# A change to a kernel

A Trainium2 kernel in raw Bass. Each change is traced through the code before it is run; then its result is given, and at the end why.

## The inputs

From the reference program:

~~~python
kernel_name = 'mk_adj_resnorm_d2_adj_r2_546a28'
_drawn_inputs = setup_inputs
def setup_inputs(seed: int=0):
    np.random.seed(seed)
    _w = jnp.asarray
    def _rec_inputs():
        import jax
        import jax.numpy as jnp
        _gk = jax.random.key(seed)
        x = -0.0004776 + 1.001 * jax.random.normal(jax.random.fold_in(_gk, 1), (1354, 512), jnp.float32)
        _a = jax.random.bernoulli(jax.random.fold_in(_gk, 2), 0.00295421, (1354, 1354))
        _a = jnp.logical_or(_a, jnp.eye(1354, dtype=bool))
        _af = _a.astype(jnp.float32)
        adj = _af
        return (x, adj)
    x, adj = _rec_inputs()
    def _L0_gnn_setup():
        import jax, jax.numpy as jnp
        import numpy as np
        N, H, E, HEADS = (1500, 512, 10000, 8)
        DK = H // HEADS
        key = jax.random.key(seed)
        k1, k2, k3, k4 = jax.random.split(key, 4)
        inst_feature = jax.random.normal(k1, (N, H), dtype=jnp.float32)
        rel_pair_index = jax.random.randint(k2, (E, 2), 0, N, dtype=jnp.int64)
        agg = jnp.zeros((N, N), dtype=jnp.float32)
        agg = agg.at[rel_pair_index[:, 0], rel_pair_index[:, 1]].set(1.0)
        agg = agg.at[jnp.arange(N), jnp.arange(N)].set(1.0)
        std = float(np.sqrt(2.0 / (H + DK)))
        Wq = jax.random.normal(k3, (H, H), dtype=jnp.float32) * std
        Wk = jax.random.normal(k4, (H, H), dtype=jnp.float32) * std
        bq = jnp.zeros((H,), dtype=jnp.float32)
        bk = jnp.zeros((H,), dtype=jnp.float32)
        return {'inst_feature': inst_feature, 'aggregator_matrix': agg, 'rel_pair_index': rel_pair_index, 'Wq': Wq, 'bq': bq, 'Wk': Wk, 'bk': bk}
    _L0_gnn_all = _L0_gnn_setup()
    _L0_gnn_in = {k: v for k, v in _L0_gnn_all.items() if k in ('rel_pair_index', 'Wq', 'bq', 'Wk', 'bk')}
    del _L0_gnn_all
    def _L1_gnn_setup():
        import jax, jax.numpy as jnp
        import numpy as np
        N = 4096
        IN_FEATURES = 512
        OUT_FEATURES = 512
        key = jax.random.key(seed)
        k_x, k_adj, k_w, k_b = jax.random.split(key, 4)
        x = jax.random.normal(k_x, (N, IN_FEATURES), dtype=jnp.float32)
        adj = jax.random.uniform(k_adj, (N, N), dtype=jnp.float32)
        stdv = 1.0 / np.sqrt(OUT_FEATURES)
        weight = jax.random.uniform(k_w, (IN_FEATURES, OUT_FEATURES), dtype=jnp.float32, minval=-stdv, maxval=stdv)
        bias = jax.random.uniform(k_b, (OUT_FEATURES,), dtype=jnp.float32, minval=-stdv, maxval=stdv)
        return {'x': x, 'adj': adj, 'weight': weight, 'bias': bias}
    _L1_gnn_all = _L1_gnn_setup()
    _L1_gnn_in = {k: v for k, v in _L1_gnn_all.items() if k in ('weight', 'bias')}
    del _L1_gnn_all
    return {'x': x, 'adj': adj, 'L0_gnn_rel_pair_index': _L0_gnn_in['rel_pair_index'], 'L0_gnn_Wq': _L0_gnn_in['Wq'], 'L0_gnn_bq': _L0_gnn_in['bq'], 'L0_gnn_Wk': _L0_gnn_in['Wk'], 'L0_gnn_bk': _L0_gnn_in['bk'], 'L1_gnn_weight': _L1_gnn_in['weight'], 'L1_gnn_bias': _L1_gnn_in['bias']}
def setup_inputs(seed=0):
    import zlib
    import numpy as np
    out = dict(_drawn_inputs(seed))
    spreads = {'L0_gnn_bq': (0.0, 2.0), 'L0_gnn_bk': (0.0, 2.0)}
    factors = {'L0_gnn_Wq': 40.394, 'L0_gnn_Wk': 46.139, 'L1_gnn_bias': 3.95}
    for name, (base, spread) in spreads.items():
        noise = np.random.default_rng([zlib.crc32(name.encode()), seed]).standard_normal(out[name].shape)
        drawn = base * np.exp(spread * noise) if base else spread * noise
        out[name] = jnp.asarray(drawn.astype(out[name].dtype))
    for name, factor in factors.items():
        out[name] = (out[name] * factor).astype(out[name].dtype)
    return out
~~~

## The kernel

This version passes the check below. Parts that the changes do not touch are left out, as marked.

~~~python
import numpy as np
import concourse.bass as bass
from concourse import mybir
from contextlib import ExitStack
N = 1354
H = 512
E = 10000
HEADS = 8
DK = H // HEADS
P = 128
T = (N + P - 1) // P
LAST = N - (T - 1) * P
NP = T * P
KF = H // P
EP = P
EC = -(-E // EP)
SLOTS = 64
TOP = 8
# ... lines 19 to 27 left out
CASTS_AFTER = {0: (4,), 1: (5,), 2: (6,), 3: (7, 8), 4: (9,), 5: (10,)}
LOOKS_IN = {8: (0, 1, 2, 3), 9: (4, 5, 6, 7)}
LOOK_AT = (0, 3, 6, 9)
# ... lines 31 to 36 stand in the diff
LAST_PARTS = ((0, 320), (320, H))
OUTS = 6
EARLY = 2
RING = 3
YS = 4
GW = H + 2
XS = 64.0
WS = 256.0
# ... lines 45 to 49 left out
FAR = 4096.0
GONE = -1e30
def resnorm_graph(nc, x, adj, pairs, pairs_left, b_qk, w1, b1, adj_t, adj_cols, wq_t, wk_t, adj_diag, out):
    f32, f16, bf16, i32 = mybir.dt.float32, mybir.dt.float16, mybir.dt.bfloat16, mybir.dt.int32
    i16, u8 = mybir.dt.int16, mybir.dt.uint8
    ALU, ACT, AX = mybir.AluOpType, mybir.ActivationFunctionType, mybir.AxisListType
    width = [P] * (T - 1) + [LAST]
    with ExitStack() as ctx:
        def sb(name, shape, dt=f32):
            return ctx.enter_context(nc.sbuf_tensor(name, shape, dt))
        def sem(name):
            return ctx.enter_context(nc.semaphore(name))
# ... lines 62 to 67 stand in the diff
        x_sb = sb("x_sb", [P, T, H])
        xs = sb("xs", [P, 2, T, H], f16)
        x1s = sb("x1s", [P, 2, T, H], f16)
        adjT = sb("adjT", [P, T, NP], f16)
# ... lines 72 to 78 stand in the diff
        whl = sb("whl", [P, 2, KF, H], f16)
        bias_col = sb("bias_col", [P, 2, KF])
        bias_q = sb("bias_q", [P, KF])
        xd = sb("xd", [P, 2, H])
        y = sb("y", [P, 2, H])
# ... lines 84 to 87 left out
        onehot = sb("onehot", [P, P * TOP], f16)
        stackL = sb("stackL", [P, NP], f16)
        bit_eye = sb("bit_eye", [P, T, WP + 1], f16)
        fold_eye = sb("fold_eye", [P, WP], f16)
# ... lines 92 to 98 stand in the diff
        below16 = sb("below16", [P, P], f16)
        slot_of = sb("slot_of", [P, P], f16)
        slot_no = sb("slot_no", [P, P, TOP], f16)
        earlier = sb("earlier", [P, SLOTS])
        col_no = sb("col_no", [P, NP], f16)
# ... lines 104 to 106 left out
        ed_i = sb("ed_i", [P, EC, 2], i32)
# ... lines 108 to 144 left out
        total = sb("total", [P, 1])
# ... lines 146 to 148 left out
        slot = sb("slot", [P, 16])
        slot_i = sb("slot_i", [P, 2], i32)
        count_i = sb("count_i", [P, 1], i32)
        raw = wraw[:, :]
        at = 0
# ... lines 154 to 159 left out
        subs16 = spread.bitcast(f16)
        spread_bf = spread.bitcast(bf16).rearrange("p (a h g) -> p a h g", a=2, h=HEADS)
        vsame16 = vsame.bitcast(f16)[:, 0:P]
        head_of = take(2)
        gsub, q, kk, dx1 = map(take, (GW, H, H, H))
        xsT, xoT, kT_slots = (take(KF * SLOTS) for _ in range(3))
        xsT, xoT = (a.bitcast(f16).rearrange("p (a n) -> p a n", a=2) for a in (xsT, xoT))
        qk = take(KF * P).rearrange("p (k two g) -> p k two g", k=KF, two=2)
        score = take(HEADS * EXTRA).rearrange("p (h g) -> p h g", h=HEADS)
# ... lines 169 to 175 stand in the diff
        d_prob, d_share = flat_stage[:, 0:N], flat_stage[:, N:2 * N]
        d_shareT = flat_stage[:, 2 * N:2 * N + NP].rearrange("p (k i) -> p k i", k=T)
        d_xT, d_qT = y[:, 0, :], y[:, 1, :]
        d_x1, d_y = xd[:, 0, :], xd[:, 1, :]
        x32 = xs[:, :, :, :].rearrange("p a t h -> p (a t h)").bitcast(f32).rearrange("p (t h) -> p t h", t=T)
        kT = x1s[:, :, :, :].rearrange("p a t h -> p (a t h)").bitcast(f32).rearrange("p (k i) -> p k i", k=KF)
# ... lines 182 to 184 left out
        tr = [ctx.enter_context(nc.psum_tensor(f"tr{i}", [P, 512], f32)) for i in range(3)]
# ... lines 186 to 188 left out
        edges_loaded, left_loaded, w1_loaded, wq_loaded, wk_loaded, bias_loaded = map(sem, ("edges_loaded", "left_loaded", "w1_loaded", "wq_loaded", "wk_loaded", "bias_loaded"))
        x_loaded = [sem(f"x_loaded{i}") for i in range(4)]
        adj_loaded = [sem(f"adj_loaded{i}") for i in range(RING)]
        diag_loaded, counts_stored, idx_ready, edges_looked_up = map(sem, ("diag_loaded", "counts_stored", "idx_ready", "edges_looked_up"))
        row_stored, col_stored, row_spread, col_spread = map(sem, ("row_stored", "col_stored", "row_spread", "col_spread"))
        y_stored = [sem(f"y_stored{i}") for i in range(YS)]
        pad_zeroed, consts, slot_consts, late_consts, bit_eye_ready = map(sem, ("pad_zeroed", "consts", "slot_consts", "late_consts", "bit_eye_ready"))
        dve_step, pool_step, edges_split = map(sem, ("dve_step", "pool_step", "edges_split"))
        x_hi, x_lo, w1_hi, w1_lo = map(sem, ("x_hi", "x_lo", "w1_hi", "w1_lo"))
        first_cast, adj_cast, words_done, words_folded, table_ready = map(sem, ("first_cast", "adj_cast", "words_done", "words_folded", "table_ready"))
        first_loaded = [sem(f"first_loaded{i}") for i in range(len(FIRST_PARTS))]
        hot_ready, looked, picked, selected = map(sem, ("hot_ready", "looked", "picked", "selected"))
        sums_done, coefs_ready = map(sem, ("sums_done", "coefs_ready"))
        y_ready, stats_ready, x1_ready, x1_hi, x1_lo = map(sem, ("y_ready", "stats_ready", "x1_ready", "x1_hi", "x1_lo"))
        mix_done, mix_hi, mix_lo, keys_ready, dots_done = map(sem, ("mix_done", "mix_hi", "mix_lo", "keys_ready", "dots_done"))
        moments_ready, root_ready, slot_moments, slot_root = map(sem, ("moments_ready", "root_ready", "slot_moments", "slot_root"))
        top_ready, top_found, flags_ready, numbered, many_ready, many_counted, onehot_ready, compacted = map(sem, ("top_ready", "top_found", "flags_ready", "numbered", "many_ready", "many_counted", "onehot_ready", "compacted"))
        count_ready = sem("count_ready")
        slot_idx_ready, xsub_in, xobj_in, gsub_in = map(sem, ("slot_idx_ready", "xsub_in", "xobj_in", "gsub_in"))
        spread_ready, subs_spread, same_ready = map(sem, ("spread_ready", "subs_spread", "same_ready"))
# ... lines 209 to 217 stand in the diff
        general_in, rows_in, general_step, early_read = map(sem, ("general_in", "rows_in", "general_step", "early_read"))
        turn = sem("turn")
        out_stored = [sem(f"out_stored{i}") for i in range(4)]
        last_stored = [sem(f"last_stored{i}") for i in range(2)]
        block = ctx.enter_context(nc.Block())
        def rows(ap2d, t):
            return ap2d[t * P:t * P + width[t], :]
        KEYS = 1
        KEY_TURNS = 5
        ROWS = KEYS + T * KEY_TURNS
        HEAD_TURNS = 4
        TAIL = 5 + HEADS * HEAD_TURNS
        ROW_TURNS = TAIL + 9
        HALVES = ROWS + T * ROW_TURNS
        MIX = HALVES + 1
        MIX_TURNS = 2
        FINISHED = MIX + KF * MIX_TURNS
# ... lines 235 to 241 stand in the diff
            for t in range(T):
                sp.dma_start(x32[0:width[t], t, :], rows(x, t)).then_inc(general_in, 16)
            sp.wait_ge(map_clear, 1)
            for t in range(T):
                sp.dma_start(rows(live_map, t), d_adj[0:width[t]]).then_inc(map_zeroed, 16)
            sp.wait_ge(map_marked, 16 * EC)
            for t in range(T):
                sp.wait_ge(turn, ROWS + t * ROW_TURNS)
                sp.dma_start(d_adj[0:width[t]], rows(adj, t)).then_inc(rows_in, 16)
                sp.dma_start(d_live[0:width[t]], rows(live_map, t)).then_inc(rows_in, 16)
            sp.wait_ge(turn, FINISHED)
        def general_pool(pool):
            pool.wait_ge(map_idx_ready, 1)
            pool.wait_ge(map_zeroed, 16 * T)
            for c in range(EC):
                nc.gpsimd.indirect_dma_start(
                    out=live_flat, out_offset=bass.IndirectOffsetOnAxis(ap=ed_idx[0:EP, c:c + 1], axis=0),
                    in_=ones[0:EP, 0:1], in_offset=None, bounds_check=N * N - 1, oob_is_err=False).then_inc(map_marked, 16)
                pool.wait_ge(map_marked, 16 * (c + 1))
            pool.wait_ge(turn, FINISHED)
        def general_pe(pe):
            mm = nc.tensor.matmul
            with pe.Fori(0, T) as t:
                at = KEYS + t * KEY_TURNS
                pe.wait_ge(turn, at + 1)
# ... lines 267 to 275 left out
            with pe.Fori(0, T) as t:
                at = ROWS + t * ROW_TURNS
# ... lines 278 to 312 left out
        def general_act(act):
            A = nc.scalar
            with act.Fori(0, T) as t:
                at = KEYS + t * KEY_TURNS
# ... lines 317 to 322 left out
            with act.Fori(0, T) as t:
                at = ROWS + t * ROW_TURNS
# ... lines 325 to 330 left out
                for h in range(HEADS):
                    act.wait_ge(turn, at + 5 + HEAD_TURNS * h + 2)
                    A.activation(d_prob, d_score, ACT.Exp, bias=d_s[:, 4:5], accum_out=d_s[:, 7:8])
                    A.activation(d_s[:, 8:10], d_s[:, 5:7], ACT.Exp).then_inc(turn, 1)
                act.wait_ge(turn, at + TAIL + 2)
# ... lines 336 to 339 left out
                act.wait_ge(turn, at + TAIL + 5)
                A.activation(d_st[:, 10:11], d_st[:, 7:8], ACT.Sqrt, bias=eps[:]).then_inc(turn, 1)
                act.wait_ge(turn, at + TAIL + 7)
                A.activation(d_x1, d_y, ACT.Identity, bias=d_st[:, 9:10], scale=d_st[:, 8:9]).then_inc(turn, 1)
            act.wait_ge(turn, FINISHED)
        def general_dve(dve):
# ... lines 346 to 349 left out
            def step(ins):
                nonlocal k
                k += 1
                ins.then_inc(general_step, 1)
                dve.wait_ge(general_step, base + k)
# ... lines 355 to 360 stand in the diff
            V.memset(d_adj, 0.0).then_inc(map_clear, 1)
            V.memset(d_live, 0.0).then_inc(turn, 1)
            dve.wait_ge(general_in, 16 * T)
            done = k
            with dve.Fori(0, T) as t:
                at = KEYS + t * KEY_TURNS
                dve.wait_ge(turn, at)
                V.tensor_copy(d_x, x32[:, bass.ds(t, 1), :].rearrange("p o h -> p (o h)")).then_inc(turn, 1)
            s = d_s
            with dve.Fori(0, T) as t:
                base = done + t * ROW_STEPS
                k = 0
                at = ROWS + t * ROW_TURNS
                dve.wait_ge(turn, at)
# ... lines 375 to 385 left out
                for h in range(HEADS):
# ... lines 387 to 401 left out
                    if h == 0:
                        ins = V.tensor_scalar(d_share, d_prob, s[:, 14:15], None, ALU.mult)
                    else:
                        ins = V.scalar_tensor_tensor(d_share, d_prob, s[:, 14:15], d_share, ALU.mult, ALU.add)
# ... lines 406 to 429 left out
            V.memset(mix[:, :, :, N:NP], 0.0).then_inc(turn, 1)
            with dve.Fori(0, KF) as f:
                base = done + T * (ROW_STEPS + 2) + f * 3
                k = 0
                at = MIX + f * MIX_TURNS
                dve.wait_ge(turn, at + 1)
                for b, (i, j) in enumerate(SPANS):
                    high = mix[:, 0, bass.ds(f, 1), i:j].rearrange("p o i -> p (o i)")
                    low = mix[:, 1, bass.ds(f, 1), i:j].rearrange("p o i -> p (o i)")
# ... lines 439 to 444 left out
        def last_bank(half):
            return (out_bank(T - 1), tr[0])[half]
        def sum_bank(i):
            return (acc[0], acc[1], tr[2])[i % 3]
        def mix_bank(u):
# ... lines 450 to 455 stand in the diff
        def _(sp):
            sp.dma_start(ed_i[:], pairs.rearrange("(p c) two -> p c two", p=EP)).then_inc(edges_loaded, 16)
            for g, (a, b) in enumerate(FIRST_PARTS):
                sp.dma_start(stage[:, 0:2, a * P:b * P],
                             adj_t[0:2].rearrange("t p c -> p t c")[:, :, a * P:b * P]).then_inc(first_loaded[g], 16)
                if g < 3:
                    sp.dma_start(x_sb[:, a:b, :], x[a * P:b * P, :].rearrange("(t p) h -> p t h", p=P)).then_inc(x_loaded[g], 16)
            sp.dma_start(x_sb[:, T - 2, :], rows(x, T - 2)).then_inc(x_loaded[3], 16)
            sp.dma_start(x_sb[0:64, T - 1, :], x[(T - 1) * P:(T - 1) * P + 64, :]).then_inc(x_loaded[3], 16)
            sp.wait_ge(pad_zeroed, 1)
            sp.dma_start(x_sb[64:LAST, T - 1, :], x[(T - 1) * P + 64:N, :]).then_inc(x_loaded[3], 16)
            def load_adj(t):
                if t >= RING + 2:
                    sp.wait_ge(adj_cast, t - RING - 1)
# ... lines 470 to 488 left out
            sp.dma_start(bias_col[:, :, :], b_qk).then_inc(bias_loaded, 16)
            sp.wait_ge(adj_cast, T - 2)
# ... lines 491 to 498 stand in the diff
                sp.wait_ge(z_normed, n + 1)
                sp.dma_start(rows(out, t), y4(n)[0:width[t]]).then_inc(out_stored[n % 4], 16)
            sp.wait_ge(z_normed, T)
            sp.wait_ge(z_half_normed, 1)
            sp.dma_start(rows(out, OUT_ORDER[-1])[0:64, :], y4(T - 1)[0:64, :]).then_inc(last_stored[0], 16)
            for b in range(4):
                sp.wait_ge(out_stored[b], 16 * len(range(b, T - 1, 4)))
            for half in range(2):
                sp.wait_ge(last_stored[half], 16)
        @block.gpsimd
        def _(pool):
            nc.gpsimd.memset(x_sb[64:P, T - 1, :], 0.0).then_inc(pad_zeroed, 1)
# ... lines 511 to 513 left out
            nc.gpsimd.memset(ones[:], 1.0).then_inc(pool_step, 1)
# ... lines 515 to 530 left out
            nc.gpsimd.memset(earlier[:], 1.0).then_inc(late_consts, 1)
            for half in range(2):
                pool.wait_ge(late_consts, 1 + half)
                part = earlier[64 * half:64 * half + 64, :]
                nc.gpsimd.affine_select(out=part, in_=part, compare_op=ALU.is_gt, fill=0.0,
                                        base=0, pattern=[[-1, SLOTS]], channel_multiplier=1).then_inc(late_consts, 1)
            pool.wait_ge(late_consts, 3)
            nc.gpsimd.iota(col_no[:], pattern=[[1, NP]], base=0, channel_multiplier=0,
                           allow_small_or_imprecise_dtypes=True).then_inc(late_consts, 1)
            pool.wait_ge(idx_ready, 1)
            for c in range(LOOKED):
# ... lines 542 to 547 stand in the diff
                    out=found[0:EP, c:c + 1], out_offset=None, in_=adj_flat,
                    in_offset=bass.IndirectOffsetOnAxis(ap=top_i[0:EP, 3, c:c + 1], axis=0)).then_inc(top_found, 16)
            pool.wait_ge(slot_idx_ready, 1)
            nc.gpsimd.indirect_dma_start(
                out=xobj, out_offset=None, in_=x,
                in_offset=bass.IndirectOffsetOnAxis(ap=slot_i[:, 1:2], axis=0)).then_inc(xobj_in, 16)
            nc.gpsimd.indirect_dma_start(
                out=xsub, out_offset=None, in_=x,
                in_offset=bass.IndirectOffsetOnAxis(ap=slot_i[:, 0:1], axis=0)).then_inc(xsub_in, 16)
# ... lines 557 to 559 left out
            nc.gpsimd.indirect_dma_start(
                out=gsub, out_offset=None, in_=sums_dram,
                in_offset=bass.IndirectOffsetOnAxis(ap=slot_i[:, 0:1], axis=0)).then_inc(gsub_in, 16)
# ... lines 563 to 574 stand in the diff
        def _(act):
            def cast_adj(t):
                act.wait_ge(adj_loaded[t % RING], 16 * (t // RING + (t % RING == 2)))
                nc.scalar.copy(adjT[:, :, t * P:(t + 1) * P],
                               stage[:, t % RING, :].rearrange("p (k i) -> p k i", k=T)).then_inc(adj_cast, 1)
            def cast_first(g):
                a, b = FIRST_PARTS[g]
                act.wait_ge(first_loaded[g], 16)
                nc.scalar.copy(adjT[:, a:b, 0:2 * P].rearrange("p k (t i) -> p t k i", t=2),
# ... lines 584 to 586 left out
            def high_x(g):
                act.wait_ge(x_loaded[g], 16 if g < 3 else 48)
                for t in range(*FIRST_PARTS[g]):
                    nc.scalar.mul(xs[:, 0, t, :], x_sb[:, t, :], XS).then_inc(x_hi, 1)
# ... lines 591 to 595 left out
            for k in range(T):
                nc.scalar.mul(bit_eye[:, k, 0:WP], fold_eye[:], WORD_ONE * 2 ** k).then_inc(bit_eye_ready, 1)
# ... lines 598 to 602 left out
            for i in range(T):
# ... lines 604 to 606 left out
                act.dma_start(sums_dram[i * P:(i + 1) * P, 0:H], y4(i)).then_inc(y_stored[i % YS], 16)
                for t in CASTS_AFTER.get(i, ()):
                    cast_adj(t)
                if i == T - 1:
                    act.dma_start(sums_dram.rearrange("(t p) c -> p t c", p=P)[:, :, H:GW], counts[:, :, :]).then_inc(counts_stored, 16)
                if i == T - 2:
                    act.wait_ge(picked, LOOKS)
                    act.wait_ge(wq_loaded, 16)
                    nc.scalar.mul(wqk_hi[0], wT[:, 0], WQS).then_inc(wqk_hi_ready, 1)
                act.wait_ge(stats_ready, i + 1)
                nc.scalar.activation(x_sb[:, i, :], y4(i), ACT.Identity, bias=st[:, i % 2, 9:10],
                                     scale=st[:, i % 2, 8:9]).then_inc(x1_ready, 1)
                act.wait_ge(x1_ready, i + 1)
                nc.scalar.mul(x1s[:, 0, i, :], x_sb[:, i, :], XS).then_inc(x1_hi, 1)
            def mix_high(u):
                i, j = SPANS[u // KF]
                act.wait_ge(mix_done, u + 1)
                nc.scalar.mul(mix[:, 0, u % KF, i:j], mix_bank(u)[:, 0:j - i], 1.0 / XS).then_inc(mix_hi, 1)
# ... lines 625 to 627 left out
            nc.scalar.mul(wqk_hi[1], wT[:, 1], WQS).then_inc(wqk_hi_ready, 1)
            act.wait_ge(bias_row_loaded, 16)
            nc.scalar.mul(bias_hl[:, 0], bias_row[:, :], WS).then_inc(bias_split, 1)
            for u in range(3):
                mix_high(u)
# ... lines 633 to 639 stand in the diff
            nc.scalar.mul(xoT[:, 0], tr[2][:, 0:KF * SLOTS], XS).then_inc(xoT_hi, 1)
            act.wait_ge(xsub_T, 1)
            nc.scalar.mul(xsT[:, 0], tr[1][:, 0:KF * SLOTS], XS).then_inc(xsT_hi, 1)
            nc.scalar.mul(xo16[:, 0], xobj, XS).then_inc(xo_hi, 1)
            act.wait_ge(k_done, 1)
            act.wait_ge(bias_loaded, 16)
            for k in range(KF):
                last = nc.scalar.activation(kT_slots[:, k * SLOTS:(k + 1) * SLOTS], tr[2][:, k * SLOTS:(k + 1) * SLOTS],
                                            ACT.Identity, bias=bias_col[:, 1, k:k + 1], scale=1.0 / (XS * WQS))
# ... lines 649 to 658 left out
            mix_high(7)
            act.wait_ge(slot_moments, 2)
            root(st[:, 1], eps[:]).then_inc(slot_root, 1)
# ... lines 662 to 672 stand in the diff
                general_act(act)
            for t in range(T):
                act.wait_ge(z_moments, t + 1)
                root(st[:, t % 2], eps[:]).then_inc(z_root, 1)
                act.wait_ge(z_stats, t + 1)
                part = y4(t) if t < T - 1 else y4(t)[:, 0:HALF]
                nc.scalar.activation(part, part, ACT.Identity, bias=st[:, t % 2, 9:10],
                                     scale=st[:, t % 2, 8:9]).then_inc(z_normed, 1)
            act.wait_ge(z_normed, T)
            act.wait_ge(z_half_normed, 1)
            act.dma_start(rows(out, OUT_ORDER[-1])[64:P, :], y4(T - 1)[64:P, :]).then_inc(last_stored[1], 16)
        @block.vector
        def _(dve):
            steps = 0
            def step(ins):
                nonlocal steps
                steps += 1
                ins.then_inc(dve_step, 1)
                dve.wait_ge(dve_step, steps)
# ... lines 692 to 728 left out
            def fold(i):
                bank, new = tr[i % 2], fold_in[:, i % 2, :]
# ... lines 731 to 756 left out
            def pick(n):
                dve.wait_ge(looked, n + 1)
                dve.wait_ge(col_spread, 16)
                part, bank = edge_slice(n), tr[n % 2]
# ... lines 761 to 767 left out
            fits = slot[:, 8:9]
# ... lines 769 to 899 left out
            V.tensor_tensor(onehot[0:EP].rearrange("p (f c) -> p f c", f=P), pos16[0:EP].unsqueeze(1).broadcast_to([EP, P, TOP]),
                            slot_no[0:EP], ALU.is_equal).then_inc(onehot_ready, 1)
# ... lines 902 to 904 left out
            V.tensor_copy(slot_i[:], slot[:, 0:2]).then_inc(slot_idx_ready, 1)
            sub, col, valid = slot[:, 3:4], slot[:, 1:2], slot[:, 2:3]
            step(V.tensor_scalar(slot[:, 5:6], valid, -1.0, FAR, ALU.add, ALU.mult))
            step(V.tensor_tensor(sub, slot[:, 0:1], slot[:, 5:6], ALU.add))
            eye = ident[0:64, 0:64]
            step(V.tensor_scalar(subs16[0:64, 0:64], eye, sub[0:64], None, ALU.mult))
            step(V.tensor_scalar(subs16[0:64, 64:128], eye, sub[0:64], None, ALU.mult))
            V.tensor_scalar(subs16[0:64, 128:192], eye, col[0:64], None, ALU.mult).then_inc(spread_ready, 1)
# ... lines 913 to 924 stand in the diff
            dve.wait_ge(same_ready, 1)
            dup_row, dup_key, rep, keep = small[:, 0:1], small[:, 1:2], small[:, 2:3], small[:, 3:4]
            junk = small[:, 16:80]
            step(V.tensor_tensor_reduce(out=junk, in0=same[:, 0:SLOTS], in1=earlier[:], scale=1.0, scalar=0.0,
                                        op0=ALU.mult, op1=ALU.max, accum_out=dup_row))
            step(V.tensor_tensor_reduce(out=junk, in0=keq, in1=earlier[:], scale=1.0, scalar=0.0,
                                        op0=ALU.mult, op1=ALU.max, accum_out=dup_key))
# ... lines 932 to 940 stand in the diff
            V.scalar_tensor_tensor(xsT[:, 1], tr[1][:, 0:KF * SLOTS], XS, xsT[:, 0], ALU.mult, ALU.subtract).then_inc(xsT_ready, 1)
            dve.wait_ge(w1_hi, 1)
            V.scalar_tensor_tensor(whl[:, 1], w1_raw, WS, whl[:, 0], ALU.mult, ALU.subtract).then_inc(w1_lo, 1)
            dve.wait_ge(xo_hi, 1)
            V.scalar_tensor_tensor(xo16[0:64, 1], xobj[0:64], XS, xo16[0:64, 0], ALU.mult, ALU.subtract).then_inc(xo_lo, 1)
            dve.wait_ge(q_done, 1)
            dve.wait_ge(keys_ready, 1)
            dve.wait_ge(biased, 16)
            for k in range(KF):
                last = V.scalar_tensor_tensor(qk[:, k], tr[1][:, k * SLOTS:(k + 1) * SLOTS].unsqueeze(1).broadcast_to([P, 2, SLOTS]),
                                              bias_q[:, k:k + 1],
                                              kT_slots[:, k * SLOTS:(k + 1) * SLOTS].unsqueeze(1).broadcast_to([P, 2, SLOTS]),
                                              ALU.add, ALU.mult)
# ... lines 954 to 956 left out
            gone = slot[:, 6:7]
# ... lines 958 to 961 left out
            high, middle, low = (score_part[:, n] for n in range(3))
# ... lines 963 to 966 left out
            V.tensor_tensor(low[0:64], rest[0:64], middle[0:64], ALU.subtract).then_inc(dve_step, 1)
# ... lines 968 to 970 left out
            V.tensor_tensor(spread_bf[:, 0], eye_bf[:, :].unsqueeze(1).broadcast_to([P, HEADS, SLOTS]),
                            high.unsqueeze(2).broadcast_to([P, HEADS, SLOTS]), ALU.mult).then_inc(scores_ready, 1)
            V.tensor_tensor(spread_bf[0:64, 1], eye_bf[0:64].unsqueeze(1).broadcast_to([64, HEADS, SLOTS]),
                            low[0:64].unsqueeze(2).broadcast_to([64, HEADS, SLOTS]), ALU.mult).then_inc(scores_ready, 1)
# ... lines 975 to 1000 left out
            norm_a, norm_b = st[:, 0], st[:, 1]
# ... lines 1002 to 1017 left out
            V.scalar_tensor_tensor(vsame16[64:P], same[64:P], vv[64:P], vsame16[64:P], ALU.mult, ALU.subtract).then_inc(shares_ready, 1)
# ... lines 1019 to 1024 left out
            step(V.scalar_tensor_tensor(q, gsub[:, 0:H], n[:, 2:3], q, ALU.mult, ALU.add))
            mix_low(6)
            dve.wait_ge(mixed, 1)
            step(V.scalar_tensor_tensor(q, tr[2][:, :], 1.0 / (XS * VS), q, ALU.mult, ALU.add))
            moments(norm_b, q).then_inc(slot_moments, 1)
            mix_low(7)
            dve.wait_ge(slot_root, 1)
            step(scale_shift(norm_a))
# ... lines 1033 to 1050 stand in the diff
                general_dve(dve)
            def finish_stats(t):
                dve.wait_ge(z_root, t + 1)
# ... lines 1054 to 1059 stand in the diff
                dve.wait_ge(z_ready, t + 1)
                if t >= 2:
                    dve.wait_ge(z_normed, t - 1)
# ... lines 1063 to 1067 left out
            for n, (a, b) in enumerate(LAST_PARTS):
                part = y4(t)[:, a:b]
                dve.wait_ge(out_done, T + n)
# ... lines 1071 to 1073 left out
                ins = V.bn_stats(last_st[:, 6 * n:6 * n + 6], part)
                if n == 0:
                    ins.then_inc(dve_step, 1)
# ... lines 1077 to 1083 left out
            part = y4(t)[:, HALF:H]
            V.tensor_scalar(part, part, st[:, t % 2, 8:9], st[:, t % 2, 9:10], ALU.mult, ALU.add).then_inc(z_half_normed, 1)
        @block.tensor
        def _(pe):
            mm = nc.tensor.matmul
# ... lines 1089 to 1107 left out
            def look(n):
                part = edge_slice(n)
# ... lines 1110 to 1151 left out
            def mix_rows(first, last):
                for u, k in MIX_ORDER[first:last]:
                    i, j = SPANS[u // KF]
                    f = u % KF
                    if k == 0 and 2 <= u < 4:
                        pe.wait_ge(y_ready, T - 3 + u)
                    elif k == 0 and u >= 4:
# ... lines 1159 to 1169 stand in the diff
            mm(acc[3][:, TOT:TOT + TOP], ones16[0:EP, :], flag[0:EP, :], start=True, stop=True).then_inc(numbered, 1)
            mix_rows(31, 37)
            pe.wait_ge(onehot_ready, 1)
            for c in range(TOP):
                last = mm(acc[3][:, CMP:CMP + 3], onehot[0:EP, c:P * TOP:TOP], top3[0:EP, c, :], start=(c == 0), stop=(c == TOP - 1))
            last.then_inc(compacted, 1)
            pe.wait_ge(many_ready, 1)
            mm(tr[1][:, 0:1], ones16[0:EP, :], many16[0:EP, :], start=True, stop=True).then_inc(many_counted, 1)
            mix_rows(37, 42)
            pe.wait_ge(spread_ready, 1)
            mm(tr[0][:, 0:192], ones16[0:64, :], subs16[0:64, 0:192], start=True, stop=True).then_inc(subs_spread, 1)
# ... lines 1181 to 1213 left out
            mm(tr[1][:, :], ones_bf[0:64, :], spread_bf[0:64, 1].rearrange("p h g -> p (h g)"), start=False, stop=True).then_inc(scores_spread, 1)
            mm(tr[2][:, HEADS:HEADS + 1], same[0:64, :], small[0:64, 3:4], start=True, stop=True).then_inc(live_done, 1)
# ... lines 1216 to 1218 left out
            mm(tr[2][:, :], vsame16, xo16[:, 0], start=True, stop=False)
            mm(tr[2][:, :], vsame16[0:64, :], xo16[0:64, 1], start=False, stop=True).then_inc(mixed, 1)
            mix_rows(88, 117)
            pe.wait_ge(change_ready, 1)
            for k in range(KF):
                last = nc.tensor.transpose(tr[0][:, k * SLOTS:(k + 1) * SLOTS], dx1[0:64, k * P:(k + 1) * P], ident[0:64, 0:64])
            last.then_inc(change_T, 1)
            mix_rows(117, 122)
            pe.wait_ge(dT_lo, 1)
# ... lines 1228 to 1234 stand in the diff
            def weigh(bank, n, columns):
                t = OUT_ORDER[n]
                for k in range(KF):
                    for m, (a, b) in enumerate(((0, 0), (0, 1), (1, 0))):
                        last = mm(bank, mix[:, a, k, t * P:(t + 1) * P], whl[:, b, k, columns], start=(k == 0 and m == 0), stop=False)
                return last
            for n in range(EARLY):
                last = weigh(out_bank(n)[:, :], n, slice(0, H))
            last.then_inc(early_read, 1)
            with overflow(pe):
                for n in range(EARLY):
                    mm(out_bank(n)[:, :], ones16[:], whl[:, 0, 0, :], start=False, stop=True)
                general_pe(pe)
                for n in range(EARLY):
                    weigh(out_bank(n)[:, :], n, slice(0, H))
# ... lines 1250 to 1263 stand in the diff
                if n >= OUTS:
                    pe.wait_ge(z_ready, n - OUTS + 1)
                else:
                    pe.wait_ge(mix_lo, (4, 4, 9, 10, 11, 12)[n])
                if n < T - 1:
                    weigh(out_bank(n)[:, :], n, slice(0, H))
                    correct(out_bank(n)[:, :], n, slice(0, H))
            for n, (a, b) in enumerate(LAST_PARTS):
# ... lines 1272 to 1296 left out
    inputs = lay_out(inputs)
# ... lines 1298 to 1307 left out
~~~

## The check

Each version is built for the chip and then run in the instruction-level simulator with its race detector on. The run must end, and the outputs must be finite and agree with the reference within bounds. A version can fail by a data race, a semaphore race, a deadlock, NaN or inf, wrong values, a read of memory that it has not written, or a refusal by the build. The simulator fills memory that was never written with NaN and refuses most reads of bytes that still belong to an earlier tile.

## Change 1, to the kernel above

~~~diff
--- before.py
+++ after.py
@@ -31,6 +31,11 @@
 MIX_ORDER = [(u, k) for k in range(T - 1) for u in range(2)] + [(u, T - 1) for u in range(2)] + [(u, k) for u in range(2, 12) for k in range(T)]
 OUT_ORDER = (*range(5), T - 1, *range(5, T - 1))
 BIAS_ROW = SLOTS - 1
+EVEN = 64
+ODD = LAST - EVEN
+CAP = BIAS_ROW - ODD
+BACK_PARTS = ((0, 1), (1, 5), (T - 1, T), (5, T - 1))
+BACK_BEFORE = {0: 0, 1: 1, 5: 2, 6: 3}
 SPANS = [(0, 512), (512, 1024), (1024, N)]
 UNITS = KF * len(SPANS)
 HALF = H // 2
@@ -62,6 +67,7 @@
         row_dram = nc.dram_tensor("row_dram", [LEFT * EP], f16, kind="Internal").ap()
         col_dram = nc.dram_tensor("col_dram", [LEFT * EP], u8, kind="Internal").ap()
         sums_dram = nc.dram_tensor("sums_dram", [NP, GW], f32, kind="Internal").ap()
+        x1_dram = nc.dram_tensor("x1_dram", [N, H], f32, kind="Internal").ap()
         live_map = nc.dram_tensor("live_map", [N, N], f32, kind="Internal").ap()
         live_flat = live_map.rearrange("i (j o) -> (i j) o", o=1)
         adj_flat = adj.rearrange("i (j o) -> (i j) o", o=1)
@@ -72,7 +78,7 @@
         stage = sb("stage", [P, RING, NP])
         flat_stage = stage[:, :, :].rearrange("p r n -> p (r n)")
         w1_raw = flat_stage[:, 0:KF * H].rearrange("p (k o) -> p k o", k=KF)
-        col_rows = flat_stage[0:BIAS_ROW, KF * H:KF * H + N]
+        col_rows = flat_stage[:, KF * H:KF * H + N]
         counts = sb("counts", [P, T, 2])
         wraw = sb("wraw", [P, 3 * KF * H])
         wT = sb("wT", [P, 2, KF, H])
@@ -92,7 +98,12 @@
         folded = sb("folded", [P, WP], i32)
         fold_in = sb("fold_in", [P, 2, WP], i32)
         table = sb("table", [P, P], f16)
-        stackR = sb("stackR", [P, 2, H], f16)
+        stackR = sb("stackR", [P, H], f16)
+        adj_tail = sb("adj_tail", [P, NP], f16)
+        free = KF * H + N
+        x1_odd = flat_stage[0:SLOTS, free:free + H]
+        x1_tail = flat_stage[:, free + H:free + H + H // 2].bitcast(f16)
+        back_i = sb("back_i", [SLOTS, 1], i32)
         ident = sb("ident", [P, P])
         ones = sb("ones", [P, P])
         ones16 = sb("ones16", [P, P], f16)
@@ -169,7 +180,7 @@
         assert at <= 3 * KF * H
         bias_row = raw[0:1, 3 * KF * H - 2 * H:3 * KF * H - H]
         bias_hl = raw[0:1, 3 * KF * H - H:3 * KF * H].bitcast(f16).rearrange("p (a h) -> p a h", a=2)
-        dT = onehot[:, 0:2 * KF * SLOTS].rearrange("p (a n) -> p a n", a=2)
+        dT = onehot[:, :].rearrange("p (a k two s) -> p a k two s", a=2, k=KF, two=2)
         mix = xs[:, :, :, :].rearrange("p a t h -> p (a t h)").rearrange("p (a k i) -> p a k i", a=2, k=KF)
         d_adj, d_live, d_mask, d_score = (raw[:, n * N:(n + 1) * N] for n in range(4))
         d_x = raw[:, 4 * N:4 * N + H]
@@ -209,9 +220,12 @@
         xsub_T, xobj_T, xsT_ready, xoT_ready, q_done, k_done = map(sem, ("xsub_T", "xobj_T", "xsT_ready", "xoT_ready", "q_done", "k_done"))
         xsT_hi, xoT_hi, xo_hi, xo_lo, wqk_hi_ready, wqk_lo_ready = map(sem, ("xsT_hi", "xoT_hi", "xo_hi", "xo_lo", "wqk_hi_ready", "wqk_lo_ready"))
         cols_in, cols_laid, scores_ready, scores_spread = map(sem, ("cols_in", "cols_laid", "scores_ready", "scores_spread"))
+        tail_laid, odd_zeroed, odd_in, odd_laid = map(sem, ("tail_laid", "odd_zeroed", "odd_in", "odd_laid"))
+        x1_stored, back_ready, row_ready, x1_scattered = map(sem, ("x1_stored", "back_ready", "row_ready", "x1_scattered"))
+        x1_back = [sem(f"x1_back{i}") for i in range(len(BACK_PARTS))]
         live_done, exps_in, exps_done, shares_ready, mixed = map(sem, ("live_done", "exps_in", "exps_done", "shares_ready", "mixed"))
         qk_read, change_ready, change_T, dT_hi, dT_lo = map(sem, ("qk_read", "change_ready", "change_T", "dT_hi", "dT_lo"))
-        dS_done, right_hi, right_lo, low_ready = map(sem, ("dS_done", "right_hi", "right_lo", "low_ready"))
+        dS_done, right_hi, right_lo = map(sem, ("dS_done", "right_hi", "right_lo"))
         bias_row_loaded, bias_split, biased, ones_laid, out_done, z_ready, z_moments, z_root = map(sem, ("bias_row_loaded", "bias_split", "biased", "ones_laid", "out_done", "z_ready", "z_moments", "z_root"))
         z_stats, z_normed, z_half_normed = map(sem, ("z_stats", "z_normed", "z_half_normed"))
         map_clear, map_idx_ready, map_zeroed, map_marked = map(sem, ("map_clear", "map_idx_ready", "map_zeroed", "map_marked"))
@@ -235,7 +249,7 @@
         ROW_STEPS = 8 + HEADS * 11 + 3 + 3
         def overflow(eng):
             eng.wait_ge(count_ready, 1)
-            return eng.If(eng.value_load(count_i[0:1, 0:1], min_val=0, max_val=E) > SLOTS)
+            return eng.If(eng.value_load(count_i[0:1, 0:1], min_val=0, max_val=E) > CAP)
         def general_sp(sp):
             sp.wait_ge(turn, KEYS)
             sp.wait_ge(early_read, 1)
@@ -355,6 +369,8 @@
             dve.wait_ge(counts_stored, 16)
             for b in range(YS):
                 dve.wait_ge(y_stored[b], 16 * len(range(b, T, YS)))
+            for part in x1_back:
+                dve.wait_ge(part, 16)
             step(V.tensor_scalar(pos_all, ed_ok[0:EP], -float(N * N), float(N * N), ALU.mult, ALU.add))
             step(V.tensor_tensor(pos_all, pos_all, ed_lin[0:EP], ALU.add))
             V.tensor_copy(ed_idx[0:EP], pos_all).then_inc(map_idx_ready, 1)
@@ -450,6 +466,8 @@
             return acc[(2, 4, 0, 1)[u % 4]]
         def y4(t):
             return (y if t % 4 < 2 else xd)[:, t % 2, :]
+        def twice(bank):
+            return bank[:, 0:KF * SLOTS].rearrange("p (k s) -> p k s", k=KF).unsqueeze(2).broadcast_to([P, KF, 2, SLOTS])
         def edge_slice(n):
             return slice(n * EB * EP, min((n + 1) * EB, LEFT) * EP)
         @block.sync
@@ -491,8 +509,30 @@
             sp.dma_start(w1_raw, w1.rearrange("(k p) o -> p k o", p=P)).then_inc(w1_loaded, 16)
             sp.dma_start(wT[:, 0], wq_t.rearrange("(k p) o -> p k o", p=P)).then_inc(wq_loaded, 16)
             sp.dma_start(wT[:, 1], wk_t.rearrange("(k p) o -> p k o", p=P)).then_inc(wk_loaded, 16)
+            for half in range(2):
+                sp.dma_start(adj_tail[EVEN * half:EVEN * half + EVEN, 0:N], adjT[0:EVEN, T - 1, 0:N]).then_inc(tail_laid, 16)
+            for t in range(T):
+                sp.wait_ge(x1_ready, t + 1)
+                sp.dma_start(rows(x1_dram, t), x_sb[0:width[t], t, :]).then_inc(x1_stored, 16)
+            sp.wait_ge(x1_hi, T)
+            sp.dma_start(x1_tail[0:EVEN, :], x1s[0:EVEN, 0, T - 1, :]).then_inc(tail_laid, 16)
+            sp.wait_ge(x1_lo, T)
+            sp.dma_start(x1_tail[EVEN:P, :], x1s[0:EVEN, 1, T - 1, :]).then_inc(tail_laid, 16)
+            sp.wait_ge(odd_zeroed, 1)
+            sp.dma_start(x1_odd[CAP:BIAS_ROW, :], x_sb[EVEN:LAST, T - 1, :]).then_inc(odd_in, 16)
+            sp.wait_ge(ones_laid, 1)
+            for half in range(2):
+                sp.dma_start(stackL[SLOTS * half + CAP:SLOTS * half + BIAS_ROW, 0:N], adjT[EVEN:LAST, T - 1, 0:N]).then_inc(odd_laid, 16)
             sp.wait_ge(bias_split, 2)
-            sp.dma_start(stackR[BIAS_ROW:BIAS_ROW + 1, :, :], bias_hl[:, :, :]).then_inc(biased, 16)
+            for half in range(2):
+                at = SLOTS * half + BIAS_ROW
+                sp.dma_start(stackR[at:at + 1, :], bias_hl[:, half, :]).then_inc(biased, 16)
+            sp.wait_ge(x1_scattered, 16)
+            for n, (a, b) in enumerate(BACK_PARTS):
+                if b < T:
+                    sp.dma_start(x_sb[:, a:b, :], x1_dram[a * P:b * P, :].rearrange("(t p) h -> p t h", p=P)).then_inc(x1_back[n], 16)
+                else:
+                    sp.dma_start(x_sb[0:LAST, a, :], rows(x1_dram, a)).then_inc(x1_back[n], 16)
             with overflow(sp):
                 general_sp(sp)
             for n, t in enumerate(OUT_ORDER[:-1]):
@@ -542,6 +582,8 @@
                 nc.gpsimd.indirect_dma_start(
                     out=ed_adj[0:EP, c:c + 1], out_offset=None, in_=adj_flat,
                     in_offset=bass.IndirectOffsetOnAxis(ap=ed_idx[0:EP, c:c + 1], axis=0)).then_inc(edges_looked_up, 16)
+            pool.wait_ge(adj_cast, T - 2)
+            nc.gpsimd.memset(x1_odd, 0.0).then_inc(odd_zeroed, 1)
             pool.wait_ge(top_ready, 1)
             for c in range(TOP):
                 nc.gpsimd.indirect_dma_start(
@@ -563,12 +605,20 @@
             pool.wait_ge(adj_cast, T - 2)
             nc.gpsimd.indirect_dma_start(
                 out=col_rows, out_offset=None, in_=adj_cols,
-                in_offset=bass.IndirectOffsetOnAxis(ap=slot_i[0:BIAS_ROW, 0:1], axis=0)).then_inc(cols_in, 16)
+                in_offset=bass.IndirectOffsetOnAxis(ap=slot_i[:, 0:1], axis=0)).then_inc(cols_in, 16)
             pool.wait_ge(ones_laid, 1)
             for rows_in in (cols_in, xsub_in, xobj_in, gsub_in):
                 pool.wait_ge(rows_in, 16)
-            nc.gpsimd.tensor_copy(stackL[0:BIAS_ROW, 0:N], col_rows).then_inc(cols_laid, 1)
-            pool.wait_ge(cols_laid, 1)
+            nc.gpsimd.tensor_copy(stackL[0:CAP, 0:N], col_rows[0:CAP]).then_inc(cols_laid, 1)
+            nc.gpsimd.tensor_copy(stackL[SLOTS:SLOTS + CAP, 0:N], col_rows[SLOTS:SLOTS + CAP]).then_inc(cols_laid, 1)
+            pool.wait_ge(cols_laid, 2)
+            pool.wait_ge(back_ready, 1)
+            pool.wait_ge(row_ready, 1)
+            pool.wait_ge(x1_stored, 16 * T)
+            nc.gpsimd.indirect_dma_start(
+                out=x1_dram, out_offset=bass.IndirectOffsetOnAxis(ap=back_i[:, 0:1], axis=0),
+                in_=q[0:SLOTS, :], in_offset=None, bounds_check=N - 1, oob_is_err=False).then_inc(x1_scattered, 16)
+            pool.wait_ge(x1_scattered, 16)
             with overflow(pool):
                 general_pool(pool)
         @block.scalar
@@ -633,7 +683,7 @@
             act.wait_ge(w1_loaded, 16)
             nc.scalar.mul(whl[:, 0], w1_raw, WS).then_inc(w1_hi, 1)
             act.wait_ge(late_consts, 4)
-            nc.scalar.activation(stackL[0:64, :], col_no[0:64, :], ACT.Identity, bias=ones[0:64, 0:1], scale=0.0).then_inc(ones_laid, 1)
+            nc.scalar.activation(stackL[:, :], col_no[:, :], ACT.Identity, bias=ones[:, 0:1], scale=0.0).then_inc(ones_laid, 1)
             mix_high(3)
             act.wait_ge(xobj_in, 16)
             act.wait_ge(xobj_T, 1)
@@ -662,11 +712,10 @@
             mix_high(8)
             mix_high(9)
             act.wait_ge(change_T, 1)
-            nc.scalar.mul(dT[:, 0, :], tr[0][:, 0:KF * SLOTS], XS).then_inc(dT_hi, 1)
-            act.wait_ge(change_ready, 1)
-            nc.scalar.mul(stackR[64:P, 0, :], dx1[64:P, :], WS).then_inc(right_hi, 1)
+            nc.scalar.mul(dT[:, 0], twice(tr[0]), XS).then_inc(dT_hi, 1)
             act.wait_ge(dS_done, 1)
-            nc.scalar.mul(stackR[0:BIAS_ROW, 0, :], tr[2][0:BIAS_ROW, :], 1.0 / XS).then_inc(right_hi, 1)
+            for at in (SLOTS, 0):
+                nc.scalar.mul(stackR[at:at + BIAS_ROW, :], tr[2][at:at + BIAS_ROW, :], 1.0 / XS).then_inc(right_hi, 1)
             mix_high(10)
             mix_high(11)
             with overflow(act):
@@ -913,12 +962,11 @@
             dve.wait_ge(many_counted, 1)
             step(V.scalar_tensor_tensor(total[:], tr[1][:, 0:1], 2.0 * SLOTS, seen[:, TOP - 1:TOP], ALU.mult, ALU.add))
             V.tensor_scalar(count_i[:], total[:], float(E), None, ALU.min).then_inc(count_ready, 1)
-            step(V.tensor_scalar(fits, total[:], float(SLOTS), None, ALU.is_le))
-            dve.wait_ge(late_consts, 4)
-            V.tensor_scalar(stackL[64:P, :], col_no[64:P, :], sub[64:P], None, ALU.is_equal).then_inc(low_ready, 1)
+            step(V.tensor_scalar(fits, total[:], float(CAP), None, ALU.is_le))
             mix_low(2)
             V.tensor_scalar(head_of[:, 0:1], row_no[:, 0:1], float(DK), None, ALU.is_lt)
             V.tensor_scalar(head_of[:, 1:2], row_no[:, 0:1], float(DK), None, ALU.is_ge)
+            dve.wait_ge(late_consts, 4)
             dve.wait_ge(subs_spread, 1)
             step(V.tensor_scalar(same, tr[0][:, 0:P], sub, None, ALU.is_equal))
             V.scalar_tensor_tensor(keq, tr[0][:, P:P + SLOTS], col, same[:, 0:SLOTS], ALU.is_equal, ALU.mult).then_inc(same_ready, 1)
@@ -932,9 +980,13 @@
             step(V.scalar_tensor_tensor(rep, dup_row, 0.0, valid, ALU.is_equal, ALU.mult))
             step(V.tensor_tensor(rep, rep, fits, ALU.mult))
             step(V.scalar_tensor_tensor(keep, dup_key, 0.0, valid, ALU.is_equal, ALU.mult))
+            step(V.tensor_scalar(slot[0:SLOTS, 10:11], rep[0:SLOTS], -FAR, FAR, ALU.mult, ALU.add))
+            V.tensor_tensor(back_i[:, :], slot[0:SLOTS, 10:11], slot[0:SLOTS, 0:1], ALU.add).then_inc(back_ready, 1)
             dve.wait_ge(bias_split, 1)
             V.scalar_tensor_tensor(bias_hl[:, 1], bias_row[:, :], WS, bias_hl[:, 0], ALU.mult, ALU.subtract).then_inc(bias_split, 1)
             mix_low(3)
+            dve.wait_ge(odd_in, 16)
+            step(V.tensor_scalar(x1_odd, x1_odd, fits[0:SLOTS], None, ALU.mult))
             dve.wait_ge(xoT_hi, 1)
             V.scalar_tensor_tensor(xoT[:, 1], tr[2][:, 0:KF * SLOTS], XS, xoT[:, 0], ALU.mult, ALU.subtract).then_inc(xoT_ready, 1)
             dve.wait_ge(xsT_hi, 1)
@@ -1033,18 +1085,17 @@
             step(V.tensor_scalar(kk, kk, norm_a[:, 8:9], norm_a[:, 9:10], ALU.mult, ALU.add))
             dve.wait_ge(slot_root, 2)
             step(scale_shift(norm_b))
-            step(V.tensor_scalar(q, q, norm_b[:, 8:9], norm_b[:, 9:10], ALU.mult, ALU.add))
-            step(V.tensor_tensor(dx1, q, kk, ALU.subtract))
-            V.tensor_scalar(dx1, dx1, rep, None, ALU.mult).then_inc(change_ready, 1)
+            V.tensor_scalar(q, q, norm_b[:, 8:9], norm_b[:, 9:10], ALU.mult, ALU.add).then_inc(row_ready, 1)
+            dve.wait_ge(row_ready, 1)
+            step(V.tensor_tensor(dx1[0:SLOTS], q[0:SLOTS], kk[0:SLOTS], ALU.subtract))
+            V.scalar_tensor_tensor(dx1[0:SLOTS], dx1[0:SLOTS], rep[0:SLOTS], x1_odd, ALU.mult, ALU.add).then_inc(change_ready, 1)
             mix_low(8)
             mix_low(9)
             dve.wait_ge(dT_hi, 1)
-            V.scalar_tensor_tensor(dT[:, 1, :], tr[0][:, 0:KF * SLOTS], XS, dT[:, 0, :], ALU.mult, ALU.subtract).then_inc(dT_lo, 1)
+            V.scalar_tensor_tensor(dT[:, 1], twice(tr[0]), XS, dT[:, 0], ALU.mult, ALU.subtract).then_inc(dT_lo, 1)
             dve.wait_ge(right_hi, 1)
-            V.scalar_tensor_tensor(stackR[64:P, 1, :], dx1[64:P, :], WS, stackR[64:P, 0, :], ALU.mult, ALU.subtract).then_inc(right_lo, 1)
-            dve.wait_ge(right_hi, 2)
-            V.scalar_tensor_tensor(stackR[0:BIAS_ROW, 1, :], tr[2][0:BIAS_ROW, :], 1.0 / XS, stackR[0:BIAS_ROW, 0, :],
-                                   ALU.mult, ALU.subtract).then_inc(right_lo, 1)
+            low = slice(SLOTS, SLOTS + BIAS_ROW)
+            V.scalar_tensor_tensor(stackR[low, :], tr[2][low, :], 1.0 / XS, stackR[low, :], ALU.mult, ALU.subtract).then_inc(right_lo, 1)
             mix_low(10)
             mix_low(11)
             with overflow(dve):
@@ -1054,6 +1105,8 @@
                 scale_shift(st[:, t % 2]).then_inc(z_stats, 1)
             for t in range(T - 1):
                 dve.wait_ge(out_done, t + 1)
+                if t in BACK_BEFORE:
+                    dve.wait_ge(x1_back[BACK_BEFORE[t]], 16)
                 if t >= 4:
                     dve.wait_ge(out_stored[t % 4], 16 * (t // 4))
                 V.scalar_tensor_tensor(y4(t), out_bank(t)[:, :], 1.0 / WS, x_sb[:, OUT_ORDER[t], :], ALU.mult, ALU.add).then_inc(z_ready, 1)
@@ -1159,11 +1212,14 @@
                         pe.wait_ge(mix_lo, u - 3)
                     if u == 0:
                         pe.wait_ge(x1_lo, k + 1)
-                    for half in range(2):
-                        ins = mm(mix_bank(u)[:, 0:j - i], x1s[0:width[k], half, k, f * P:(f + 1) * P], adjT[0:width[k], k, i:j],
-                                 start=(k == 0 and half == 0), stop=(k == T - 1 and half == 1))
-                    if k == T - 1:
-                        ins.then_inc(mix_done, 1)
+                    if k < T - 1:
+                        for half in range(2):
+                            mm(mix_bank(u)[:, 0:j - i], x1s[:, half, k, f * P:(f + 1) * P], adjT[:, k, i:j],
+                               start=(k == 0 and half == 0), stop=False)
+                    else:
+                        pe.wait_ge(tail_laid, 16 * 4)
+                        mm(mix_bank(u)[:, 0:j - i], x1_tail[:, f * P:(f + 1) * P], adj_tail[:, i:j],
+                           start=False, stop=True).then_inc(mix_done, 1)
             mix_rows(0, 31)
             pe.wait_ge(flags_ready, 1)
             mm(acc[3][:, PRE:PRE + TOP], below16[0:EP, :], flag[0:EP, :], start=True, stop=True)
@@ -1228,7 +1284,7 @@
             pe.wait_ge(w1_lo, 1)
             for k in range(KF):
                 for n, (a, b) in enumerate(((0, 0), (0, 1), (1, 0))):
-                    last = mm(tr[2][0:64, :], dT[:, a, k * SLOTS:(k + 1) * SLOTS], whl[:, b, k, :],
+                    last = mm(tr[2][:, :], dT[:, a, k].rearrange("p two s -> p (two s)"), whl[:, b, k, :],
                               start=(k == 0 and n == 0), stop=(k == KF - 1 and n == 2))
             last.then_inc(dS_done, 1)
             mix_rows(122, UNITS * T)
@@ -1250,14 +1306,12 @@
             def correct(bank, n, columns):
                 t = OUT_ORDER[n]
                 if n == 0:
-                    pe.wait_ge(cols_laid, 1)
-                    pe.wait_ge(low_ready, 1)
+                    pe.wait_ge(cols_laid, 2)
+                    pe.wait_ge(odd_laid, 16 * 2)
                     pe.wait_ge(right_hi, 2)
-                    pe.wait_ge(right_lo, 2)
-                    pe.wait_ge(biased, 16)
-                for half in range(2):
-                    last = mm(bank, stackL[:, t * P:(t + 1) * P], stackR[:, half, columns], start=False, stop=(half == 1))
-                last.then_inc(out_done, 1)
+                    pe.wait_ge(right_lo, 1)
+                    pe.wait_ge(biased, 16 * 2)
+                mm(bank, stackL[:, t * P:(t + 1) * P], stackR[:, columns], start=False, stop=True).then_inc(out_done, 1)
             for n in range(EARLY):
                 correct(out_bank(n)[:, :], n, slice(0, H))
             for n in range(EARLY, T):
~~~

### Trace

1. The diff, in order.
- Constants: EVEN=64, LAST=1354-1280=74, ODD=10, CAP=63-10=53; BACK_PARTS, BACK_BEFORE.
- `x1_dram` [N,H] added; `col_rows` widened to 128 partitions.
- `stackR` becomes [P,H]. `adj_tail`, `x1_odd`, `x1_tail` and `back_i` are new.
- `dT` gains a "two" dim; new semaphores; `low_ready` gone.
- Overflow threshold SLOTS becomes CAP; general_dve waits on `x1_back`; `twice` added.
- SP: tail copies, x1 stores, odd rows, two `biased` DMAs instead of one, read-back DMAs.
- Pool: memset of `x1_odd`, 128-row gather, two copies, scatter.
- ACT: full `ones_laid`, doubled `dT`, two `stackR` halves.
- DVE: no low stackL, `back_i`, odd scaling, `row_ready`, changed `dx1`, `dT` low, one low `stackR`, `x1_back` waits.
- PE: tail matmul, 128-row dS, single-matmul `correct`.

2. Space in stage. free = 4*512+1354 = 3402. `x1_odd` covers 3402:3914 and `x1_tail` covers 3914:4170, inside 3*1408 = 4224. Both lie in ring slot 2 (2816:4224). Are ring casts finished before the overwrite? Pool does `wait_ge(adj_cast, T - 2)` = 9, which is casts t=2..10. SP already waits the same value before w1. ACT casts finish at i=5, before ACT's `picked` wait at i=9, so the pool wait makes no cycle.

3. Tail matmul. `adj_tail` rows 0:64 and 64:128 both take `adjT[0:64, T-1]`. `x1_tail` takes the high part, then the low part. One K=128 matmul gives (hi+lo)*adj for 64 rows. SPANS end at N, so unwritten columns N:NP of `adj_tail` are never read. `tail_laid` receives four increments of 16 and PE waits for 64, the whole total. The k<10 matmuls carry `stop=False` and k=10 carries `stop=True`. MIX_ORDER 20 and 21 are (0,10) and (1,10), where the wait is first met. SP needs x1_hi and x1_lo at 11, which need no mix result, so no cycle appears.

4. Odd rows. `x1_odd` is zeroed on 0:64 (`odd_zeroed`), then rows 53:63 are DMA'd (`odd_in`), then scaled by `fits` after `wait_ge(odd_in, 16)`. `dx1 = (q-kk)*rep + x1_odd`. With total ≤ 53, slots 53..62 have rep 0, so they hold pure x1. `stackL` rows 53:63 and 117:127 get `adjT[64:74, T-1]`, ordered after `ones_laid` and before `odd_laid` 32. Pool copies touch 0:53 and 64:117, so they are disjoint. Rows 63 and 127 stay ones. With overflow `fits` is 0 and the correction vanishes.

5. Right side. dT is 2*4*2*64 = 1024 f16, exactly P*TOP. dS fills tr[2] on 128 partitions. ACT writes rows 64:127 first, then 0:63. DVE waits `right_hi` 1 and reads tr[2][64:127] while ACT may read tr[2][0:63]. Is that a bank conflict? The Trainium skill's PSUM page ties collisions to bank × 32-partition quadrant; the quadrants are 2,3 against 0,1, so this is clean.

6. Operand shape of `twice`: free dims (64,4), (0,2), (1,64), a middle broadcast that cannot be merged. ACT takes it. For `scalar_tensor_tensor`, the printed uses have at most two unmergeable free dims. The Trainium skill does not say how many this instruction takes, though it says the three-3-D-pattern tensor_tensor layout has no immediate. A build refusal remains possible, not shown.

7. Scatter and read-back. `back_i` = 4096 - 4096*rep + row: either the row, or above N-1 and dropped. Pool waits `back_ready`, `row_ready` and `x1_stored` 176 before scattering. SP waits `x1_scattered` 16 and only then overwrites x_sb. The x_sb readers (ACT high, DVE low, the stores, the odd DMA) are covered by x1_hi/x1_lo T, x1_stored, and odd_in through DVE's row_ready. Output order is 0,1,2,3,4,10,5..9: parts (0,1), (1,5), (10,11), (5,10) are waited at n=0,1,5,6. Correct. In general_dve the new `x1_back` waits stand before `V.memset(d_adj, 0.0)`, so q is not overwritten under the scatter.

8. `biased`. Before: one DMA of both halves, total 16. After: `for half in range(2)` issues `sp.dma_start(stackR[at:at + 1, :], bias_hl[:, half, :]).then_inc(biased, 16)` twice with no wait between, total 32. PE's wait was raised: `pe.wait_ge(biased, 16 * 2)`. Are there other waiters? DVE, just before the qk loop, still has `dve.wait_ge(biased, 16)`, in a printed line no hunk touches.

9. What that wait protects. `bias_hl` is raw[0:1, 5632:6144], carved from the same `raw` as the take() buffers, asserted only to end by 6144. The following loop writes `qk` and reads nothing of stackR; later lines write `score`, also a take() buffer, so the wait guards the reuse of bias_hl's bytes by `score`. The exact offset of `score` depends on left-out take() lines.

10. Is value 16 unambiguous? Two DMAs are in flight on one semaphore. The Trainium skill's DMA page says each DMA adds its 16 in pieces as its engines finish, that completion is not FIFO per issuing engine, and that two DMAs sharing a semaphore let a wait pass before the earlier has landed. So 16 can come from either DMA, or from 8+8. Could another DVE wait establish both first? SP issues both after `bias_split` 2, odd_in and odd_laid. DVE has odd_in, but that precedes the bias DMAs on SP. `q_done` and `keys_ready` do not come from these DMAs, and PE's 32 wait comes later, in `correct`. Nothing printed orders the second increment against the DVE wait.

11. Other new multi-DMA semaphores: tail_laid (64 of 64), x1_stored (176 of 176), odd_laid (32 of 32), and x1_back with one semaphore per part. Each is waited at its full total. cols_laid 2, right_hi 1 then 2 and row_ready 1 have compute increments from a single in-order engine. Only `biased` is waited part-way.

12. Weighing. The new arithmetic and memory ordering hold. The stale DVE wait of 16 on a semaphore raised twice by unordered DMAs is present on every schedule, and can be met by different increments. The possible data race on bias_hl against `score` is its consequence and depends on unseen offsets. The shape question in step 6 is less certain. The forecast is a semaphore race on `biased`.

Verdict before the run: it fails with a semaphore race (chance of passing: 12 in 100).

### Result

The version was refused by the build.

~~~text
AssertionError: scalar_tensor_tensor: in0 lowers to [[512, 128], [64, 4], [0, 2], [1, 64]], which has 3 free dimensions of more than one element; the compiler back end takes at most two besides the partition dimension (contiguous dimensions merge: slice or rearrange the operand so that they do, or issue one scalar_tensor_tensor per outer index) (the compiler back end: "ScalarTensorTensor instruction requires 2D or 3D inputs")
  line 1359, in kernel: resnorm_graph(nc, *args)
  line 733, in resnorm_graph: @block.vector
  line 1095, in _: V.scalar_tensor_tensor(dT[:, 1], twice(tr[0]), XS, dT[:, 0], ALU.mult, ALU.subtract).then_inc(dT_lo, 1)
~~~

## Trying a fix

Step 6 raised this refusal: the message's [64, 4], [0, 2], [1, 64] are in0's free dimensions, `twice(tr[0])`, where `dT[:, 1]` is written; two is the limit. One instruction per copy has no broadcast. Steps 8 to 10 found DVE's partial wait on `biased`; it needs the full 32.

~~~diff
--- before.py
+++ after.py
@@ -998,5 +998,5 @@
             dve.wait_ge(q_done, 1)
             dve.wait_ge(keys_ready, 1)
-            dve.wait_ge(biased, 16)
+            dve.wait_ge(biased, 16 * 2)
             for k in range(KF):
                 last = V.scalar_tensor_tensor(qk[:, k], tr[1][:, k * SLOTS:(k + 1) * SLOTS].unsqueeze(1).broadcast_to([P, 2, SLOTS]),
@@ -1093,5 +1093,8 @@
             mix_low(9)
             dve.wait_ge(dT_hi, 1)
-            V.scalar_tensor_tensor(dT[:, 1], twice(tr[0]), XS, dT[:, 0], ALU.mult, ALU.subtract).then_inc(dT_lo, 1)
+            for n in range(2):
+                last = V.scalar_tensor_tensor(dT[:, 1, :, n, :], tr[0][:, 0:KF * SLOTS].rearrange("p (k s) -> p k s", k=KF),
+                                              XS, dT[:, 0, :, n, :], ALU.mult, ALU.subtract)
+            last.then_inc(dT_lo, 1)
             dve.wait_ge(right_hi, 1)
             low = slice(SLOTS, SLOTS + BIAS_ROW)
~~~

Each patched instruction has free dimensions 4 by 64, and together they write both copies. `dT_lo` still rises once, on the later one. The wait for 32 counts both bias DMAs, whose issue needs only work ahead of it, so no cycle appears. ACT's three-dimensional `twice` was built before the vector block without complaint. The residual risks are a later build limit, the concurrent reads of `tr[2]` in different quadrants, and left-out lines; a pass is likely. Chance of passing: 80 in 100.

The patched version passed the check.

The run confirms that the build takes the two instructions and that the whole version passes; it was not run on a chip. The patch cures the refusal and keeps `dT` doubled, at the price of two instructions for one. One instruction per `k`, as in the `qk` loop, would also do. No run tested the wait for 32 alone, so the race on `biased` rests on the code.

## Why change 1 failed

By the message, `scalar_tensor_tensor` takes at most two free dimensions that do not merge. Before the change the output and both tensor inputs were plain runs: `dT[:, 1, :]`, `tr[0][:, 0:KF * SLOTS]` and `dT[:, 0, :]`.

The second fault has its own rule, from the code and the DMA page: where two unordered DMAs raise one semaphore, of that semaphore's values only their full sum shows that a given one of them has landed. One DMA of 16 made the old wait whole.

On a chip. The build refuses this version, so no program exists and nothing reaches a chip.

The trace in hindsight. Step 6 reached the right place and listed the right dimensions, but ranked a possible refusal below a semaphore race. The printed uses, such as `qk[:, k]` with its `broadcast_to([P, 2, SLOTS])`, stay at two. That was a ground for doubt, and a refusal comes before any run.

The race of steps 8 to 10 is a second fault by the code: the second DMA's increment is ordered neither after the DVE wait nor after the first DMA's. The failing version never ran, so no run showed it. The patched version does not have it.

Step 10 also says that SP issues the bias DMAs after `odd_in` and `odd_laid`. SP waits there on `odd_zeroed`, `ones_laid` and `bias_split`; the odd-row DMAs are issued earlier, but SP does not wait for their completion.

To carry over. When an edit reshapes a `scalar_tensor_tensor` operand, for instance with a broadcast dimension in the middle, count the free dimensions of more than one element that remain after merging. More than two is refused by the build, even where the output is contiguous.
